# A change to a kernel

A Trainium2 kernel in raw Bass. Each change is traced through the code before it is run; then its result is given, and at the end why.

## The inputs

From the reference program:

~~~python
kernel_name = 'mk_prb_d1_jaxref_r8_40f429'
~~~

The reference program's inputs, by name, type and shape:

~~~text
L0_attn_x: float32 [4, 512, 128]
L0_attn_Wq: float32 [128, 128]
L0_attn_bq: float32 [128]
L0_attn_Wk: float32 [128, 128]
L0_attn_bk: float32 [128]
L0_attn_Wv: float32 [128, 128]
L0_attn_bv: float32 [128]
L0_attn_Wo: float32 [128, 128]
L0_attn_bo: float32 [128]
L0_ffn_w_ln1: float32 [128]
L0_ffn_w_ln2: float32 [128]
L0_ffn_W_kvd: float32 [128, 32]
L0_ffn_W_qd: float32 [128, 32]
L0_ffn_W_ku: float32 [32, 64]
L0_ffn_W_qu: float32 [32, 64]
L0_ffn_W_vu: float32 [32, 128]
L0_ffn_W_ropeq: float32 [32, 64]
L0_ffn_W_ropek: float32 [128, 64]
L0_ffn_W_o: float32 [128, 128]
L0_ffn_Wg_s: float32 [128, 128]
L0_ffn_Wu_s: float32 [128, 128]
L0_ffn_Wd_s: float32 [128, 128]
L0_ffn_Wg_r: float32 [7, 128, 128]
L0_ffn_Wu_r: float32 [7, 128, 128]
L0_ffn_Wd_r: float32 [7, 128, 128]
L0_ffn_W_router: float32 [128, 7]
L0_ffn_routing_bias: float32 [7]
~~~

## The kernel

This version passes the check below. Parts that the changes do not touch are left out, as marked.

~~~python
from contextlib import ExitStack
import numpy as np
import concourse.bass as bass
from concourse import mybir
F32 = mybir.dt.float32
BF16 = mybir.dt.bfloat16
U32 = mybir.dt.uint32
ALU = mybir.AluOpType
ACT = mybir.ActivationFunctionType
AX = mybir.AxisListType
P = 128
B = 4
S = 512
D = 128
H = 16
HD = 8
HH = HD // 2
LAT = D // 4
NT = S // P
TILES = B * NT
CHUNK = 16
DIL = 3
PAIR = 2 * CHUNK
LPH_CHUNKS = -(-S // (DIL * CHUNK))
LPH_PAIRS = -(-LPH_CHUNKS // 2)
LOCAL_PAIRS = S // PAIR
PAIRS = LOCAL_PAIRS + DIL * LPH_PAIRS
SX = LPH_CHUNKS * CHUNK * DIL
X = H // 2
VX = 2 * HD + 2
ER = 7
NE = ER + 1
LN_EPS = 1e-5
RMS_EPS = 1e-5
SCALE = float(HD) ** -0.5
NEG = -1e30
TERMS = 6
STORES = ((slice(0, 3), slice(3, 5), slice(5, 6)), (slice(1, 6, 2), slice(0, 5, 4), slice(2, 3)))
SLOT = 64
SHIFT_ROW = TERMS * HD
STACK_ROWS = SHIFT_ROW + 2
FILL = SLOT - SHIFT_ROW
P_RING = 2
PT_RING = 1
KD_PARTS = 4
OUTPUT_AT = 3
WARM = {("WF",): 14, ("XT", 0, 1): 8, ("MA", 0, 0): 6}
def columns(widths):
    at, found = 0, {}
    for name, width in widths:
        found[name] = slice(at, at + width)
        at += width
    return found, at
WIDE, WIDE_END = columns([(n, D) for n in ("Wq", "Wk", "Wv", "Wo")] + [("W_ropek", H * HH), ("W_o", D), ("W_router", ER)]
                         + [(n, 1) for n in ("bq", "bk", "bv", "w_ln1", "w_ln2")])
LATS, LAT_END = columns([("W_kvd", D), ("W_qd", D), ("W_ku", H * HH), ("W_qu", H * HH), ("W_ropeq", H * HH),
                         ("W_vu", D)])
BANKS = {"A": 2, "B": 3, "M": 2}
def local_units():
    units = []
    for first in range(0, PAIRS, 8):
        pairs = range(first, min(first + 8, PAIRS))
        runs = []
        for n, p in enumerate(pairs):
# ... lines 65 to 78 left out
LUNITS = local_units()
NLU = len(LUNITS)
LOCAL_UNITS = LOCAL_PAIRS // 8
QUADS = -(-PAIRS // 4)
LOCAL_QUADS = LOCAL_PAIRS // 4
SEGMENTS = ((0, LOCAL_QUADS), (LOCAL_QUADS, QUADS))
def pair_tokens(pair):
    if pair < LOCAL_PAIRS:
        return PAIR * pair, 1, PAIR
    r, n = divmod(pair - LOCAL_PAIRS, LPH_PAIRS)
    return r + DIL * PAIR * n, DIL, min(PAIR, (LPH_CHUNKS - 2 * n) * CHUNK)
GROUP_ORDER = [0, 1, 2, 3]
LEAD = 2
def score_units():
    units = []
    for g in GROUP_ORDER:
        for i in reversed(range(NT)):
            n = S // ((i + 1) * P)
            units += [(i, list(range(h, min(h + n, 4 * g + 4)))) for h in range(4 * g, 4 * g + 4, n)]
    return units
UNITS = score_units()
PER_GROUP = len(UNITS) // (H // 4)
def exp_units(g, j):
    n = max(1, 512 // (S - j * P))
    return [list(range(h, h + n)) for h in range(4 * g, 4 * g + 4, n)]
SPREAD = {
    "scores": [(-0.425, 4.13)],
    "local": [(-0.415, 0.151), (0.682, 1.537), (1.566, 2.55), (2.462, 3.111)],
    "project": [(-0.241, 0.196), (0.2, 1.358), (1.405, 2.134)],
    "stacks": [(-0.922, -0.922), (0.514, 0.514), (1.48, 1.48), (2.141, 2.141)],
    "values": [(-2.253, -2.253), (0.262, 0.262), (1.367, 1.367), (3.099, 3.099)],
    "norm": [(1.467, 1.901), (2.152, 2.731), (3.484, 3.677), (4.411, 4.977)],
    "experts": [(3.974, 5.368)],
    "statistics": [(-1.535, -1.535)],
}
def merged(*parts):
    keyed = [(lo + (hi - lo) * (k + 0.5) / len(one), n, k, step)
             for n, (one, lo, hi) in enumerate(parts) for k, step in enumerate(one)]
    return [step for x in sorted(keyed, key=lambda x: x[:3]) for step in (x[3] if isinstance(x[3], list) else [x[3]])]
def plan():
    def project(b):
        return [("LN", b), ("XT", b, 0), ("LK", b), ("LQ", b)] + [("LV", b, n) for n in range(-(-QUADS // 4))] + [("XT", b, 1), ("MA", b, 0), ("MB", b, 0),
                ("MA", b, 1), ("MB", b, 1)]
    def scores():
        groups = [(b, g) for b in range(B) for g in GROUP_ORDER]
        found, shift, late = [], [], []
        for n in range(len(groups) + LEAD):
            here = groups[n] if n < len(groups) else None
            back = groups[n - LEAD] if n >= LEAD else None
            exps = [("E",) + back + (j, u) for j in range(NT) for u in range(len(exp_units(back[1], j)))] if back else []
            for k in range(PER_GROUP):
                unit = []
                if here:
                    unit.append(("S", here[0], PER_GROUP * GROUP_ORDER.index(here[1]) + k))
                if back:
                    unit.append(exps[k])
                found.append(unit + late + (shift if k == 1 else []))
                late = []
                if back and (k + 1 == PER_GROUP or exps[k + 1][3] != exps[k][3]):
                    late = [("PV",) + exps[k][1:4]]
                if back and k == OUTPUT_AT and n > LEAD:
                    done = groups[n - LEAD - 1]
                    found.append([("Y",) + done])
                    if done[1] == GROUP_ORDER[-1]:
                        found += [[("YT", done[0])], [("X1", done[0])]]
            shift = [("SHIFT",) + here] if here else []
        b = B - 1
        return found + [late, [("Y", b, GROUP_ORDER[-1])], [("YT", b)], [("X1", b)]]
    def norm(b):
        return [("R2", b), ("R3", b), ("X2T", b), ("ROUTE", b), ("PICK", b)]
    def local(b):
        steps = [("VD", b, 0)]
        for k in range(NLU + 1):
            if k < NLU:
                steps.append(("LS", b, k))
            if k == NLU - 1:
                steps += [("KD", b + 1, n) for n in range(KD_PARTS)] if b + 1 < B else [("WX",)]
            if k:
                steps.append(("LO", b, k - 1))
                if k == LOCAL_UNITS:
                    steps.append(("VD", b, 1))
            if k < NLU:
                steps += [("LR", b, k), ("PT", b, k)]
            if k:
                steps.append(("LT", b, k - 1))
        return steps + [("LW", b)]
    def experts(batches):
        moe = [(c, e) for c in batches for e in range(NE)]
        steps = []
        for n in range(len(moe) + 1):
            if n < len(moe):
                steps.append(("GU",) + moe[n])
            if n:
                steps.append(("DOWN",) + moe[n - 1])
        return steps
    first = project(0)
    lead = [step for step in first if step == ("XT", 0, 1) or step[0] in ("MA", "MB")]
    steps = first[:1] + [("WF",)] + lead + [("ST", 0)]
    steps += [step for step in first[1:] if step not in lead] + [("KD", 0, n) for n in range(KD_PARTS)]
    at = SPREAD
    lists = [(experts(range(B)), *at["experts"][0]), (scores(), *at["scores"][0])]
    for b in range(B):
        lists += [(local(b), *at["local"][b]),
                  (norm(b), *at["norm"][b]), ([("ST", b)] if b else [], *at["stacks"][b]),
                  ([("MV", b)], *at["values"][b])]
    for b in range(1, B):
        lists.append(([("STATS", 1)] * (b == 1) + project(b), *at["project"][b - 1]))
    lists.append(([("STATS", 0)], *at["statistics"][0]))
    steps += merged(*lists)
    at = {step: n for n, step in enumerate(steps)}
    assert all(at["PICK", b] < at["DOWN", b, 1] and at["X1", b] < at["R2", b] for b in range(B))
    return steps
def bank_uses(step):
    kind = step[0]
    if kind in ("S", "LS", "DOWN"):
        return [("A", step)]
    if kind == "E":
        return [("B", step)]
    if kind == "GU":
        return [("B", step + (m,)) for m in range(2)]
    if kind in ("WF", "XT", "LQ", "LK", "MA", "MB", "MV", "SHIFT", "Y", "YT", "X1", "LV", "PT", "LO", "LT", "LW",
                "X2T", "ROUTE"):
        return [("M", step)]
    return []
class Ring:
    def __init__(self, steps, name):
        uses = [use for step in steps for ring, use in bank_uses(step) if ring == name]
        self.bank = {use: n % BANKS[name] for n, use in enumerate(uses)}
        self.count = {use: n // BANKS[name] + 1 for n, use in enumerate(uses)}
def numbers(steps, kinds):
    return {s: n + 1 for n, s in enumerate([s for s in steps if s[0] in kinds])}
def as_bf16(a):
    bits = np.ascontiguousarray(a, np.float32).view(np.uint32).astype(np.uint64)
    return ((bits + 0x7FFF + ((bits >> 16) & 1)) >> 16).astype(np.uint16)
def halves(square):
    return np.tile(np.concatenate([square[0:SLOT], square[SLOT:]], axis=1), (2, 1))
# ... lines 215 to 235 left out
def build(nc, io, out):
    steps = plan()
# ... lines 238 to 246 left out
    with ExitStack() as ctx:
        def sb(name, shape, dt=F32):
            return ctx.enter_context(nc.sbuf_tensor(name, shape, dt))
        def psum(name, shape):
            return ctx.enter_context(nc.psum_tensor(name, shape, F32))
        def sem(name):
            return ctx.enter_context(nc.semaphore(name))
# ... lines 254 to 287 left out
        qT = sb("qT", [P, SX])
        kT = sb("kT", [P, SX])
        q_part = sb("q_part", [P, 2, PAIRS, PAIR])
        k_part = sb("k_part", [P, 2, PAIRS * CHUNK])
        head_mask = sb("head_mask", [P, X])
        k_diag = sb("k_diag", [P, 2, X, PAIRS * CHUNK])
# ... lines 294 to 302 left out
        rot = sb("rot", [P, 2, S])
        parts = sb("parts", [P, 2, 3, S], BF16)
        rest = sb("rest", [P, S])
        turned = [p_loc] + [rest] * (B - 1)
# ... lines 307 to 321 left out
        hid = [late[:, GATE0 + S * (n + 2):GATE0 + S * (n + 3)] for n in range(2)]
        weighted = [q_part[:, n].rearrange("p a n -> p (a n)")[:, 0:S].rearrange("p (i d) -> p i d", i=NT) for n in range(2)]
        rt = sb("rt", [P, 6, NT, 8])
        rt_idx = sb("rt_idx", [P, NT, 8], U32)
        rt_sum = sb("rt_sum", [P, 2, NT])
        expert_w = sb("expert_w", [P, TILES, 8])
        parts_dram = nc.dram_tensor("parts_dram", [2, 2, 2, SLOT, H // 2 * S], BF16, kind="Internal").ap()
        v_dram = nc.dram_tensor("v_dram", [B, P, X, QUADS, VX], F32, kind="Internal").ap()
        rows_dram = io["c_rows"].bitcast(BF16)
        x_in = [sem(f"x_in{b}") for b in range(B)]
        eye_in, masks_in, rope_in = sem("eye_in"), sem("masks_in"), sem("rope_in")
        wide_in, lat_in = sem("wide_in"), sem("lat_in")
        late_in = sem("late_in")
        experts_in = sem("experts_in")
        k_ones_in = [sem(f"k_ones_in{i}") for i in range(2)]
        k_diag_by_dve, k_diag_by_act = sem("k_diag_by_dve"), sem("k_diag_by_act")
        heads_in = sem("heads_in")
        k_part_ready, q_part_ready = sem("k_part_ready"), sem("q_part_ready")
        v_out, v_diag_in = sem("v_out"), sem("v_diag_in")
        v_zeroed, v_rows_set = sem("v_zeroed"), sem("v_rows_set")
        parts_out = [sem(f"parts_out{side}") for side in range(2)]
        rows_out = sem("rows_out")
        stacks_in = [sem(f"stacks_in{i}") for i in range(2)]
        shift_in = [sem(f"shift_in{g}") for g in range(H // 4)]
        out_done = sem("out_done")
        set_up = sem("set_up")
# ... lines 348 to 359 left out
        rot_ready = sem("rot_ready")
# ... lines 361 to 368 left out
        v_step, g_step = sem("v_step"), sem("g_step")
        def view(tile, *dims):
            return bass.AP(tile.tensor, tile.offset, [list(tile.ap[0])] + [list(d) for d in dims])
        def bank_of(use):
            ring, i, _ = where[use]
            return banks[ring][i]
        def p_of(n):
            return p_mla[(n - 1) % P_RING]
        def loc_no(step):
            return NLU * step[1] + step[2]
        def loc_step(kind, t):
            return (kind, t // NLU, t % NLU)
        def loc_rows(step):
            return min(P, PAIR * len(LUNITS[step[2]][0]))
        def loc_tiles(step):
            return -(-len(LUNITS[step[2]][0]) // 4)
        def wait_full(eng, use):
            ring, i, n = where[use]
            eng.wait_ge(full[ring][i], n)
        def wait_drained(eng, use):
            ring, i, n = where[use]
            eng.wait_ge(drained[ring][i], n)
        def wait_free(eng, use):
            ring, i, n = where[use]
            if n > 1:
                eng.wait_ge(drained[ring][i], n - 1)
        def full_by(ins, use):
            ins.then_inc(full[where[use][0]][where[use][1]], 1)
        def drained_by(ins, use):
            ins.then_inc(drained[where[use][0]][where[use][1]], 1)
        PV_PER_B = NT * (H // 4)
        STACK_IN = 16 * 2
        SHIFT_IN = 16 * 2
        block = ctx.enter_context(nc.Block())
        @block.sync
        def _(sp):
            xv = io["x"].rearrange("b (i p) d -> p b i d", p=P)
            def load_x(b):
                sp.dma_start(x[:, b * NT:(b + 1) * NT, :], xv[:, b]).then_inc(x_in[b], 16)
# ... lines 408 to 413 left out
            for b in range(1, B):
                load_x(b)
            sp.dma_start(on_all[:], io["on_all"].broadcast_to((P, D + ER))).then_inc(late_in, 16)
            sp.dma_start(expert_ids[:], io["c_experts"]).then_inc(late_in, 16)
            sp.dma_start(head_mask[:], io["c_heads"]).then_inc(heads_in, 16)
            for n in range(2):
                for side in range(2):
# ... lines 421 to 426 left out
            for step in steps:
# ... lines 428 to 432 left out
                if kind == "VD":
                    i0, i1 = SEGMENTS[step[2]]
                    sp.wait_ge(v_out, 16 * (b + 1))
                    if step[2]:
                        wait_full(sp, ("LO", b, LOCAL_UNITS - 1))
                    elif b:
                        wait_full(sp, ("LO", b - 1, NLU - 1))
                    else:
                        sp.wait_ge(v_zeroed, 1)
                    for g in range(X):
                        sp.dma_start(v_diag[CHUNK * g:CHUNK * g + CHUNK, g, :, 0:i1 - i0, :].rearrange("k q i c -> k q (i c)"),
                                     v_dram[b, :, g, i0:i1, :].rearrange("(q k) i c -> k q (i c)", k=CHUNK)).then_inc(v_diag_in, 16)
                if kind == "MB":
                    side = step[2]
                    if b >= 2:
                        sp.wait_ge(stacks_in[b % 2], STACK_IN * (b // 2))
                    for part in range(3):
# ... lines 450 to 455 left out
                        for hp in range(2):
                            to = parts_dram[b % 2, side, hp, 0:SHIFT_ROW, :].rearrange("(t d) (a n) -> (d a) t n", d=HD, n=S)
                            sp.dma_start(to[:, terms, :], parts[hp::2, side, part:part + 1, :]
                                         .broadcast_to((SLOT, nt, S))).then_inc(parts_out[side], 16)
                if kind == "ST":
                    if b >= 2:
# ... lines 462 to 464 left out
                    for side in range(2):
# ... lines 466 to 468 left out
                        sp.dma_start(dst[0:SLOT + SHIFT_ROW].rearrange("p a n -> p (a n)"),
                                     src[0:SLOT + SHIFT_ROW, :]).then_inc(stacks_in[b % 2], 16)
                if kind == "SHIFT":
                    _, b, g = step
# ... lines 473 to 477 left out
                if kind == "WX":
                    wait_full(sp, ("LS", B - 1, NLU - 1))
                    for n, name in enumerate(("Wg", "Wu", "Wd")):
                        sp.dma_start(w_exp[:, 0, n, :], io[name + "_s"]).then_inc(experts_in, 16)
# ... lines 482 to 488 left out
        def _(pool):
            own = [0]
            def link(ins):
                own[0] += 1
                ins.then_inc(g_step, 1)
                pool.wait_ge(g_step, own[0])
            def root(n, batches, rows=2):
                c = slice(batches[0] * NT, (batches[-1] + 1) * NT)
                pool.wait_ge(sqrt_in, n)
                nc.gpsimd.tensor_tensor(nrm[:, 6:6 + rows, c], nrm[:, 4:4 + rows, c], half[:, 0:rows, c],
                                        ALU.pow).then_inc(sqrt_out, 1)
                pool.wait_ge(sqrt_out, n)
            link(nc.gpsimd.memset(half[:], 0.5))
            link(nc.gpsimd.memset(k_part[:], 0.0))
            link(nc.gpsimd.memset(q_part[:], 0.0))
            nc.gpsimd.memset(v_rows[:], 1.0).then_inc(v_rows_set, 1)
            pool.wait_ge(v_rows_set, 1)
            root(1, range(1))
            nc.gpsimd.memset(pT_loc[:], 0.0).then_inc(pT_cleared, 1)
            pool.wait_ge(pT_cleared, 1)
            for step in steps:
                if step == ("STATS", 0):
                    root(2, range(1, B))
                if step[0] == "LN":
                    b = step[1]
                    tb = slice(b * NT, (b + 1) * NT)
                    pool.wait_ge(xn_ready, b + 1)
                    if b:
                        wait_full(pool, ("XT", b - 1, 1))
                        link(nc.gpsimd.tensor_tensor(xr[:], xn[:, tb, :],
                                                     nrm[:, 3, tb].unsqueeze(2).broadcast_to((P, NT, D)), ALU.mult))
                        pool.sem_inc(xr_ready, 1)
                    pool.wait_ge(late_in, 16 * 2)
                    link(nc.gpsimd.tensor_tensor(x[:, tb, :], x[:, tb, :],
                                                 bo_all.unsqueeze(1).broadcast_to((P, NT, D)), ALU.add))
                    pool.sem_inc(bias_added, 1)
                if step[0] == "LK":
                    b = step[1]
                    wait_drained(pool, step)
                    if b:
                        pool.wait_ge(k_diag_by_act, b * KD_PARTS)
                        pool.wait_ge(k_diag_by_dve, b * KD_PARTS)
                    else:
                        pool.wait_ge(tails_ready, 1)
                    for top in range(2):
                        rows = slice(SLOT * top, SLOT * top + SLOT)
                        for par in range(2):
                            to = k_part[rows, par ^ top]
                            n = LPH_PAIRS - (par if LPH_CHUNKS % 2 else 0)
                            link(nc.gpsimd.tensor_copy(to[:, 0:S // 2].rearrange("p (n k) -> p n k", k=CHUNK),
                                                       view(kT[rows, CHUNK * par:], (PAIR, LOCAL_PAIRS), (1, CHUNK))))
                            link(nc.gpsimd.tensor_copy(
                                view(to[:, S // 2:], (CHUNK * LPH_PAIRS, DIL), (CHUNK, n), (1, CHUNK)),
                                view(kT[rows, DIL * CHUNK * par:], (1, DIL), (DIL * PAIR, n), (DIL, CHUNK))))
                    pool.sem_inc(k_part_ready, 1)
                if step[0] == "KD":
                    _, b, n = step
                    if n == 0:
                        wait_drained(pool, ("LQ", b))
                        if b:
                            wait_full(pool, ("LS", b - 1, NLU - 1))
                    top, par = divmod(n, 2)
                    rows = slice(SLOT * top, SLOT * top + SLOT)
                    to, col = q_part[rows, par ^ top], CHUNK * par
                    m = LPH_PAIRS - (par if LPH_CHUNKS % 2 else 0)
                    link(nc.gpsimd.tensor_copy(view(to[:, 0:1, col:], (PAIR, LOCAL_PAIRS), (1, CHUNK)),
                                               view(qT[rows, CHUNK * par:], (PAIR, LOCAL_PAIRS), (1, CHUNK))))
                    nc.gpsimd.tensor_copy(
                        view(to[:, LOCAL_PAIRS:, col:], (PAIR * LPH_PAIRS, DIL), (PAIR, m), (1, CHUNK)),
                        view(qT[rows, DIL * CHUNK * par:], (1, DIL), (DIL * PAIR, m), (DIL, CHUNK))).then_inc(q_part_ready, 1)
                    pool.wait_ge(q_part_ready, KD_PARTS * b + n + 1)
                if step[0] == "R2":
                    b = step[1]
                    tb = slice(b * NT, (b + 1) * NT)
                    root(b + 3, [b], 1)
                    wait_drained(pool, ("X1", b))
                    wait_drained(pool, ("LW", b))
                    link(nc.gpsimd.tensor_tensor(x[:, tb, :], x[:, tb, :], x1[:], ALU.add))
                    pool.sem_inc(summed, 1)
                if step == ("MB", 0, 0):
                    pool.wait_ge(rounded[0], 1)
                    nc.gpsimd.tensor_tensor(rest[:], rot[:, 0, :], parts[:, 0, 0, :], ALU.subtract).then_inc(rest_ready, 1)
                    pool.wait_ge(rounded[0], 2)
                    pool.wait_ge(rest_ready, 1)
                    nc.gpsimd.tensor_tensor(parts[:, 0, 2, :], rest[:], parts[:, 0, 1, :],
                                            ALU.subtract).then_inc(split_ready, 1)
                    pool.wait_ge(split_ready, 1)
                if step[0] == "DOWN":
                    _, c, e = step
                    tb = slice(c * NT, (c + 1) * NT)
                    if e == 0:
                        pool.wait_ge(summed, c + 1)
                    wait_drained(pool, step)
                    link(nc.gpsimd.tensor_tensor(x[:, tb, :], x[:, tb, :], weighted[down_no[step] % 2], ALU.add))
                    pool.sem_inc(added, 1)
                if step[0] == "MB" and step[1] > 0:
                    _, b, side = step
                    n = 2 * b + side + 1
                    pool.wait_ge(rot_ready, n)
                    pool.wait_ge(split_ready, n - 1)
                    if side == 0:
                        pool.wait_ge(parts_out[0], 16 * 6 * b)
                        pool.wait_ge(parts_out[1], 16 * 6 * b)
                    whole = rot[:, side, :]
                    hi, mid, lo = (parts[:, side, t, :] for t in range(3))
                    link(nc.gpsimd.tensor_copy(hi, whole))
                    link(nc.gpsimd.tensor_tensor(rest[:], whole, hi, ALU.subtract))
                    link(nc.gpsimd.tensor_copy(mid, rest[:]))
                    nc.gpsimd.tensor_tensor(lo, rest[:], mid, ALU.subtract).then_inc(split_ready, 1)
                    pool.wait_ge(split_ready, n)
        @block.scalar
        def _(act):
            nc.scalar.memzero(v_diag[:].rearrange("p x q i c -> p (x q i c)")).then_inc(v_zeroed, 1)
            act.wait_ge(wide_in, 16)
            def drain(use, dst, src, bias=None, scale=None):
                wait_full(act, use)
                if bias is None and scale is None:
                    ins = nc.scalar.copy(dst, src)
                elif bias is None:
                    ins = nc.scalar.activation(dst, src, ACT.Copy, scale=scale)
                else:
                    ins = nc.scalar.activation(dst, src, ACT.Identity, bias=bias)
                drained_by(ins, use)
            for step in steps:
                kind, b = step[0], step[1] if len(step) > 1 else 0
                bank = bank_of(step) if step in where else None
                if kind == "XT":
                    dst = xrT[:, b, :] if step[2] else xnT[:, b % 2, 0:S]
                    drain(step, dst, bank[:], scale=cols[:, 3:4] if step[2] else None)
                elif kind == "LQ":
                    if b:
                        act.wait_ge(q_part_ready, KD_PARTS * b)
                    drain(step, qT[:, 0:S], bank[:], bias=cols[:, 0:1])
                elif kind == "LK":
                    if b:
                        act.wait_ge(k_part_ready, b)
                    drain(step, kT[:, 0:S], bank[:], bias=cols[:, 1:2])
                elif kind == "LV":
                    n = step[2]
                    if n == 0 and b:
                        act.wait_ge(v_out, 16 * b)
                    elif n == 0:
                        act.wait_ge(v_rows_set, 1)
                    i1 = min(4 * n + 4, QUADS)
                    rows = slice(0, PAIR * (PAIRS - 4 * (i1 - 1)) if i1 == QUADS and PAIRS % 4 else P)
                    drain(step, v_rows[rows, :, 4 * n:i1, 1:VX - 1].rearrange("p x i c -> p i x c"),
                          bank[rows, 0:D * (i1 - 4 * n)].rearrange("p (i x c) -> p i x c", x=X, c=2 * HD))
                elif kind == "KD":
                    _, b, n = step
                    if n == 0:
                        act.wait_ge(heads_in, 16)
                        act.wait_ge(k_part_ready, b + 1)
                        if b:
                            wait_full(act, ("LS", b - 1, NLU - 1))
                    x = KD_PARTS + n
                    nc.scalar.activation(k_diag[:, :, x, :], k_part[:], ACT.Copy,
                                         scale=head_mask[:, x:x + 1]).then_inc(k_diag_by_act, 1)
                elif kind == "MV":
                    if b >= 2:
                        act.wait_ge(pv_done, PV_PER_B * (b - 1))
                    if b < 2:
                        act.wait_ge(ones_set, 2)
                    drain(step, v_mla[:, b % 2, :, :, 0:HD], bank[:].rearrange("p (i h d) -> p i h d", i=NT, h=H))
                elif step == ("MB", 0, 0):
                    act.wait_ge(rot_ready, 1)
                    nc.scalar.copy(parts[:, 0, 0, :], rot[:, 0, :]).then_inc(rounded[0], 1)
                    act.wait_ge(rest_ready, 1)
                    nc.scalar.copy(parts[:, 0, 1, :], rest[:]).then_inc(rounded[0], 1)
# ... lines 657 to 713 left out
                elif kind == "DOWN":
# ... lines 715 to 719 left out
                    else:
                        wait_full(act, ("LS", B - 1, NLU - 1))
                    if e == 0:
                        act.wait_ge(picked, c + 1)
# ... lines 724 to 732 left out
        def _(dve):
            own = [0]
            def link(ins):
                own[0] += 1
                ins.then_inc(v_step, 1)
                dve.wait_ge(v_step, own[0])
            def begin_statistics(batches):
# ... lines 740 to 750 left out
                link(nc.vector.reciprocal(nrm[:, 2, c], nrm[:, 4, c]))
                nc.vector.tensor_tensor(nrm[:, 5, c], mv[:, c, 1], nrm[:, 2, c], ALU.mult).then_inc(sqrt_in, 1)
            def end_statistics(batches, n):
                c = slice(batches[0] * NT, (batches[-1] + 1) * NT)
                dve.wait_ge(sqrt_out, n)
                link(nc.vector.reciprocal(nrm[:, 2, c], nrm[:, 6, c]))
                link(nc.vector.tensor_scalar(nrm[:, 1, c], nrm[:, 7, c], RMS_EPS, None, ALU.add))
                link(nc.vector.reciprocal(nrm[:, 3, c], nrm[:, 1, c]))
# ... lines 759 to 766 left out
            for step in steps:
# ... lines 768 to 770 left out
                if step == ("LK", 0):
# ... lines 772 to 774 left out
                    nc.vector.tensor_scalar(qT[:, S:], attnT[:, S:], cols[:, 0:1], None,
                                            ALU.add).then_inc(tails_ready, 1)
                    nc.vector.memset(s_loc[:], 0.0).then_inc(ones_set, 1)
                    nc.vector.memset(v_mla[:, :, :, :, HD:], 1.0).then_inc(ones_set, 1)
# ... lines 779 to 800 left out
                elif kind == "LN":
# ... lines 802 to 808 left out
                    for t in range(b * NT, b * NT + NT):
                        last = nc.vector.tensor_scalar(xn[:, t, :], x[:, t, :], mv[:, t, 0:1], nrm[:, 2, t:t + 1],
                                                       ALU.subtract, ALU.mult)
                    last.then_inc(xn_ready, 1)
                elif kind in ("MA", "MB"):
                    side, which = step[2], int(kind == "MB")
                    if b and which == 0:
                        dve.wait_ge(split_ready, 2 * (b - 1) + side + 1)
                    if which and (b or side):
                        dve.wait_ge(rot_ready, 2 * b + side)
                    if which and b:
                        dve.wait_ge(split_ready, 2 * b + side)
                    dve.wait_ge(rope_in, 16)
                    wait_full(dve, step)
                    dst = turned[b][:] if which else rot[:, side, :]
                    drained_by(nc.vector.tensor_tensor(dst, bank[:], rope[:, which, :], ALU.mult), step)
                    if which:
                        wait_drained(dve, step)
                        nc.vector.tensor_tensor(rot[:, side, :], rot[:, side, :], turned[b][:], ALU.add).then_inc(rot_ready, 1)
                    if step == ("MB", 0, 1):
                        left = turned[0]
                        dve.wait_ge(rot_ready, 2)
                        nc.vector.tensor_copy(parts[:, 1, 0, :], rot[:, 1, :]).then_inc(rounded[1], 1)
                        dve.wait_ge(rounded[1], 1)
                        link(nc.vector.tensor_tensor(left[:], rot[:, 1, :], parts[:, 1, 0, :], ALU.subtract))
                        nc.vector.tensor_copy(parts[:, 1, 1, :], left[:]).then_inc(rounded[1], 1)
                        dve.wait_ge(rounded[1], 2)
                        dve.wait_ge(split_ready, 1)
                        nc.vector.tensor_tensor(parts[:, 1, 2, :], left[:], parts[:, 1, 1, :],
                                                ALU.subtract).then_inc(split_ready, 1)
                elif kind == "KD":
                    n = step[2]
                    if n == 0:
                        dve.wait_ge(heads_in, 16)
                        dve.wait_ge(k_part_ready, b + 1)
                        if b:
                            wait_full(dve, ("LS", b - 1, NLU - 1))
                    nc.vector.tensor_scalar(k_diag[:, :, n, :], k_part[:], head_mask[:, n:n + 1], None,
                                            ALU.mult).then_inc(k_diag_by_dve, 1)
                elif kind == "S":
                    i, heads = UNITS[step[2]]
                    w = (i + 1) * P
                    wait_full(dve, step)
                    src = bank[:, 0:w * len(heads)].rearrange("p (h k) -> p h k", k=w)
                    g, m = heads[0] // 4, heads[0] % 4
                    if i >= 2:
# ... lines 855 to 858 left out
                        drained_by(nc.vector.tensor_tensor_reduce(differences[:, 0:w], masked16[:, S - w:],
                                                                  bank[:, 0:w], -1.0, -NEG, ALU.add, ALU.min, dst), step)
                    else:
                        dst = neg_max[:, g, m:m + len(heads), i]
# ... lines 863 to 954 left out
                elif kind == "PICK":
# ... lines 956 to 970 left out
                    for n in range(2):
                        link(nc.vector.tensor_tensor(rt[:, 4 + n, :, :], rt[:, 0, :, n:n + 1].broadcast_to((P, NT, 8)),
                                                     expert_ids[:].unsqueeze(1).broadcast_to((P, NT, 8)), ALU.is_equal))
                        link(nc.vector.tensor_tensor(rt[:, 4 + n, :, :], rt[:, 4 + n, :, :],
                                                     rt[:, 2, :, n:n + 1].broadcast_to((P, NT, 8)), ALU.mult))
                    nc.vector.tensor_tensor(expert_w[:, tb, :], rt[:, 4, :, :], rt[:, 5, :, :], ALU.add).then_inc(picked, 1)
                    dve.wait_ge(picked, b + 1)
                elif kind == "GU":
# ... lines 979 to 992 left out
        def _(pe):
            pe.wait_ge(set_up, 1)
            pe.wait_ge(eye_in, 16)
            def half_of(h):
                return slice(SLOT * (h // 8), SLOT * (h // 8) + SLOT)
            def maxima_matmul(step, n):
                b, (i, heads) = step[1], UNITS[step[2]]
                h, w = heads[n], (i + 1) * P
                rows = slice(half_of(h).start, half_of(h).start + SHIFT_ROW)
                return nc.tensor.matmul(bank_of(step)[:, n * w:(n + 1) * w],
                                        q_stack[b % 2][rows, h % 8, i * P:(i + 1) * P],
                                        k_stack[b % 2][rows, h % 8, 0:w], start=n == 0, stop=i >= 2,
                                        skip_group_check=True)
            def maxima_mask(step, n, low):
                i, heads = UNITS[step[2]]
                w = (i + 1) * P
                return nc.tensor.matmul(bank_of(step)[:, (n + 1) * w - P + low * SLOT:(n + 1) * w],
                                        half_eye[half_of(heads[n]), low, :],
                                        half_causal[half_of(heads[n]), low, low * SLOT:], start=False, stop=True,
                                        skip_group_check=True)
            def exp_matmul(step, m):
                _, b, g, j, u = step
                h, w = exp_units(g, j)[u][m], S - j * P
                rows = slice(half_of(h).start, half_of(h).start + STACK_ROWS)
                nc.tensor.matmul(bank_of(step)[:, m * w:(m + 1) * w], k_stack[b % 2][rows, h % 8, j * P:(j + 1) * P],
                                 q_stack[b % 2][rows, h % 8, j * P:], start=m == 0, stop=False, skip_group_check=True)
            def exp_mask(step, m, low):
                _, b, g, j, u = step
                w = S - j * P
                return nc.tensor.matmul(bank_of(step)[:, m * w:m * w + SLOT * (low + 1)],
                                        half_eye[half_of(4 * g), low, :],
                                        half_causalT[half_of(4 * g), low, 0:SLOT * (low + 1)],
                                        start=False, stop=True, skip_group_check=True)
            for step in steps:
# ... lines 1027 to 1048 left out
                elif kind in ("LQ", "LK"):
                    pe.wait_ge(wide_in, 16)
                    wait_drained(pe, ("XT", b, 0))
                    full_by(nc.tensor.matmul(bank[:], w_attn[:, int(kind == "LK"), :], xnT[:, b % 2, 0:S], start=True,
                                             stop=True), step)
                elif kind in ("MA", "MB"):
                    wait_drained(pe, ("WF",))
                    wait_drained(pe, ("XT", b, 1))
                    full_by(nc.tensor.matmul(bank[:], w_mla[:, step[2], int(kind == "MB")].rearrange("p d a e -> p (d a e)"), xrT[:, b, :], start=True,
                                             stop=True), step)
                elif kind == "MV":
                    wait_drained(pe, ("XT", b, 1))
                    wait_drained(pe, ("WF",))
                    for i in range(NT):
                        last = nc.tensor.matmul(bank[:, i * D:(i + 1) * D], xrT[:, b, i * P:(i + 1) * P], w_mla_v[:],
                                                start=True, stop=True)
                    full_by(last, step)
                elif kind == "S":
                    if step[2] == 0:
                        pe.wait_ge(stacks_in[b % 2], STACK_IN * (b // 2 + 1))
                    if step not in waits_for_e:
                        for n in range(len(UNITS[step[2]][1])):
                            last = maxima_matmul(step, n)
# ... lines 1072 to 1130 left out
                elif kind == "LV":
                    for pair in range(16 * step[2], min(16 * step[2] + 16, PAIRS)):
                        first, stp, n = pair_tokens(pair)
                        j, c = pair % 4, D * (pair // 4 % 4)
                        last = nc.tensor.matmul(bank[PAIR * j:PAIR * j + n, c:c + D].rearrange("p (x g d) -> p x g d", x=X, g=2),
                                                xnT[:, b % 2, first:first + stp * (n - 1) + 1:stp],
                                                w_attn[:, 2, :].rearrange("p (g x d) -> p x g d", g=2, x=X),
                                                start=True, stop=True, skip_group_check=True)
                    full_by(last, step)
                elif kind == "LS":
                    if step[2] == 0:
                        pe.wait_ge(k_diag_by_dve, KD_PARTS * (b + 1))
                        pe.wait_ge(k_diag_by_act, KD_PARTS * (b + 1))
                        pe.wait_ge(q_part_ready, KD_PARTS * (b + 1))
                    pairs = LUNITS[step[2]][0]
                    for t in range(loc_tiles(step)):
                        for a in range(2):
                            for j, pair in enumerate(pairs[4 * t:4 * t + 4]):
                                c = 2 * P * t + P * a
                                last = nc.tensor.matmul(bank[PAIR * j:PAIR * j + PAIR, c:c + P], q_part[:, a, pair, :],
                                                        k_diag[:, a, :, CHUNK * pair:CHUNK * pair + CHUNK],
                                                        start=True, stop=True, skip_group_check=True)
                    full_by(last, step)
# ... lines 1154 to 1183 left out
                elif kind == "LW":
                    wait_drained(pe, ("LT", b, NLU - 1))
                    for i in range(NT):
                        last = nc.tensor.matmul(bank[:, i * D:(i + 1) * D], attnT[:, i * P:(i + 1) * P], w_attn[:, 3, :],
# ... lines 1188 to 1212 left out
_TURNED = ("Wq", "Wk", "Wv", "Wo", "W_kvd", "W_qd")
_NAMES = ["L0_attn_" + n for n in ("x", "Wq", "bq", "Wk", "bk", "Wv", "bv", "Wo", "bo")] + ["L0_ffn_" + n for n in (
    "w_ln1", "w_ln2", "W_kvd", "W_qd", "W_ku", "W_qu", "W_vu", "W_ropeq", "W_ropek", "W_o", "Wg_s", "Wu_s", "Wd_s",
    "Wg_r", "Wu_r", "Wd_r", "W_router", "routing_bias")]
def kernel(**inputs):
# ... lines 1218 to 1232 left out
    for name, a in laid.items():
        arrays[f"in_{name}"] = a
        io[name] = nc.dram_tensor(f"in_{name}", a.shape, _mybir.dt.from_np(a.dtype), kind="ExternalInput").ap()
    out = nc.dram_tensor("out_0", (B, S, D), _mybir.dt.float32, kind="ExternalOutput").ap()
# ... lines 1237 to 1240 left out
~~~

## The check

Each version is built for the chip and then run in the instruction-level simulator with its race detector on. The run must end, and the outputs must be finite and agree with the reference within bounds. A version can fail by a data race, a semaphore race, a deadlock, NaN or inf, wrong values, a read of memory that it has not written, or a refusal by the build. The simulator fills memory that was never written with NaN and refuses most reads of bytes that still belong to an earlier tile.

## Change 1, to the kernel above

~~~diff
--- before.py
+++ after.py
@@ -44,7 +44,7 @@
 PT_RING = 1
 KD_PARTS = 4
 OUTPUT_AT = 3
-WARM = {("WF",): 14, ("XT", 0, 1): 8, ("MA", 0, 0): 6}
+WARM = {("WF",): 6}
 def columns(widths):
     at, found = 0, {}
     for name, width in widths:
@@ -103,12 +103,13 @@
     return [list(range(h, h + n)) for h in range(4 * g, 4 * g + 4, n)]
 SPREAD = {
     "scores": [(-0.425, 4.13)],
-    "local": [(-0.415, 0.151), (0.682, 1.537), (1.566, 2.55), (2.462, 3.111)],
-    "project": [(-0.241, 0.196), (0.2, 1.358), (1.405, 2.134)],
-    "stacks": [(-0.922, -0.922), (0.514, 0.514), (1.48, 1.48), (2.141, 2.141)],
+    "local": [(-0.415, 0.151), (0.5, 1.4), (1.5, 2.45), (2.4, 3.1)],
+    "project": [(-0.241, 0.196), (0.62, 1.35), (1.52, 2.2)],
+    "stacks": [(-0.922, -0.922), (0.514, 0.514), (1.48, 1.48), (2.3, 2.3)],
     "values": [(-2.253, -2.253), (0.262, 0.262), (1.367, 1.367), (3.099, 3.099)],
     "norm": [(1.467, 1.901), (2.152, 2.731), (3.484, 3.677), (4.411, 4.977)],
     "experts": [(3.974, 5.368)],
+    "spreads": [(0.2, 0.55), (0.95, 1.62), (1.85, 2.5)],
     "statistics": [(-1.535, -1.535)],
 }
 def merged(*parts):
@@ -151,8 +152,8 @@
         for k in range(NLU + 1):
             if k < NLU:
                 steps.append(("LS", b, k))
-            if k == NLU - 1:
-                steps += [("KD", b + 1, n) for n in range(KD_PARTS)] if b + 1 < B else [("WX",)]
+            if k == NLU - 1 and b + 1 == B:
+                steps.append(("WX",))
             if k:
                 steps.append(("LO", b, k - 1))
                 if k == LOCAL_UNITS:
@@ -162,6 +163,13 @@
             if k:
                 steps.append(("LT", b, k - 1))
         return steps + [("LW", b)]
+    def spreads(b):
+        steps = []
+        for k in range(NLU):
+            steps.append(("KU", b, k))
+            if k in (LOCAL_UNITS - 1, NLU - 1):
+                steps.append(("QD", b, int(k == NLU - 1)))
+        return steps
     def experts(batches):
         moe = [(c, e) for c in batches for e in range(NE)]
         steps = []
@@ -174,7 +182,8 @@
     first = project(0)
     lead = [step for step in first if step == ("XT", 0, 1) or step[0] in ("MA", "MB")]
     steps = first[:1] + [("WF",)] + lead + [("ST", 0)]
-    steps += [step for step in first[1:] if step not in lead] + [("KD", 0, n) for n in range(KD_PARTS)]
+    steps += [step for step in first[1:] if step not in lead]
+    steps += [("KD", 0, n) for n in range(KD_PARTS)] + [("QD", 0, n) for n in range(2)]
     at = SPREAD
     lists = [(experts(range(B)), *at["experts"][0]), (scores(), *at["scores"][0])]
     for b in range(B):
@@ -183,10 +192,16 @@
                   ([("MV", b)], *at["values"][b])]
     for b in range(1, B):
         lists.append(([("STATS", 1)] * (b == 1) + project(b), *at["project"][b - 1]))
+        lists.append((spreads(b), *at["spreads"][b - 1]))
     lists.append(([("STATS", 0)], *at["statistics"][0]))
     steps += merged(*lists)
     at = {step: n for n, step in enumerate(steps)}
     assert all(at["PICK", b] < at["DOWN", b, 1] and at["X1", b] < at["R2", b] for b in range(B))
+    assert all(at["LQ", b] < at["KU", b, 0] and at["LS", b - 1, k] < at["KU", b, k] < at["LS", b, k]
+               for b in range(1, B) for k in range(NLU))
+    assert all(at["LS", b - 1, (LOCAL_UNITS - 1, NLU - 1)[n]] < at["QD", b, n] < at["LS", b, (0, LOCAL_UNITS)[n]]
+               for b in range(1, B) for n in range(2))
+    assert all(at["KU", b - 1, NLU - 1] < at["LK", b] and at["QD", b - 1, 1] < at["LQ", b] for b in range(2, B))
     return steps
 def bank_uses(step):
     kind = step[0]
@@ -335,6 +350,7 @@
         experts_in = sem("experts_in")
         k_ones_in = [sem(f"k_ones_in{i}") for i in range(2)]
         k_diag_by_dve, k_diag_by_act = sem("k_diag_by_dve"), sem("k_diag_by_act")
+        k_diag_by_pool = sem("k_diag_by_pool")
         heads_in = sem("heads_in")
         k_part_ready, q_part_ready = sem("k_part_ready"), sem("q_part_ready")
         v_out, v_diag_in = sem("v_out"), sem("v_diag_in")
@@ -526,8 +542,10 @@
                     b = step[1]
                     wait_drained(pool, step)
                     if b:
-                        pool.wait_ge(k_diag_by_act, b * KD_PARTS)
-                        pool.wait_ge(k_diag_by_dve, b * KD_PARTS)
+                        pool.wait_ge(k_diag_by_act, KD_PARTS)
+                        pool.wait_ge(k_diag_by_dve, KD_PARTS)
+                        if b > 1:
+                            pool.wait_ge(k_diag_by_pool, NLU * (b - 1))
                     else:
                         pool.wait_ge(tails_ready, 1)
                     for top in range(2):
@@ -541,22 +559,43 @@
                                 view(to[:, S // 2:], (CHUNK * LPH_PAIRS, DIL), (CHUNK, n), (1, CHUNK)),
                                 view(kT[rows, DIL * CHUNK * par:], (1, DIL), (DIL * PAIR, n), (DIL, CHUNK))))
                     pool.sem_inc(k_part_ready, 1)
-                if step[0] == "KD":
-                    _, b, n = step
-                    if n == 0:
+                if step[0] == "KU":
+                    _, b, k = step
+                    wait_full(pool, ("LS", b - 1, k))
+                    if k == 0:
+                        pool.wait_ge(heads_in, 16)
+                        pool.wait_ge(k_part_ready, b + 1)
+                    pairs = LUNITS[k][0]
+                    c = slice(CHUNK * pairs[0], CHUNK * (pairs[-1] + 1))
+                    w = c.stop - c.start
+                    for a in range(2):
+                        ins = nc.gpsimd.tensor_tensor(k_diag[:, a, :, c],
+                                                      k_part[:, a, c].unsqueeze(1).broadcast_to((P, X, w)),
+                                                      head_mask[:].unsqueeze(2).broadcast_to((P, X, w)), ALU.mult)
+                        if a == 0:
+                            link(ins)
+                    ins.then_inc(k_diag_by_pool, 1)
+                    pool.wait_ge(k_diag_by_pool, NLU * (b - 1) + k + 1)
+                if step[0] == "QD":
+                    _, b, dilated = step
+                    if not dilated:
                         wait_drained(pool, ("LQ", b))
-                        if b:
-                            wait_full(pool, ("LS", b - 1, NLU - 1))
-                    top, par = divmod(n, 2)
-                    rows = slice(SLOT * top, SLOT * top + SLOT)
-                    to, col = q_part[rows, par ^ top], CHUNK * par
-                    m = LPH_PAIRS - (par if LPH_CHUNKS % 2 else 0)
-                    link(nc.gpsimd.tensor_copy(view(to[:, 0:1, col:], (PAIR, LOCAL_PAIRS), (1, CHUNK)),
-                                               view(qT[rows, CHUNK * par:], (PAIR, LOCAL_PAIRS), (1, CHUNK))))
-                    nc.gpsimd.tensor_copy(
-                        view(to[:, LOCAL_PAIRS:, col:], (PAIR * LPH_PAIRS, DIL), (PAIR, m), (1, CHUNK)),
-                        view(qT[rows, DIL * CHUNK * par:], (1, DIL), (DIL * PAIR, m), (DIL, CHUNK))).then_inc(q_part_ready, 1)
-                    pool.wait_ge(q_part_ready, KD_PARTS * b + n + 1)
+                    if b:
+                        wait_full(pool, ("LS", b - 1, NLU - 1 if dilated else LOCAL_UNITS - 1))
+                    for top in range(2):
+                        for par in range(2):
+                            rows = slice(SLOT * top, SLOT * top + SLOT)
+                            to, col = q_part[rows, par ^ top], CHUNK * par
+                            m = LPH_PAIRS - (par if LPH_CHUNKS % 2 else 0)
+                            if dilated:
+                                ins = nc.gpsimd.tensor_copy(
+                                    view(to[:, LOCAL_PAIRS:, col:], (PAIR * LPH_PAIRS, DIL), (PAIR, m), (1, CHUNK)),
+                                    view(qT[rows, DIL * CHUNK * par:], (1, DIL), (DIL * PAIR, m), (DIL, CHUNK)))
+                            else:
+                                ins = nc.gpsimd.tensor_copy(view(to[:, 0:1, col:], (PAIR, LOCAL_PAIRS), (1, CHUNK)),
+                                                            view(qT[rows, CHUNK * par:], (PAIR, LOCAL_PAIRS), (1, CHUNK)))
+                            link(ins)
+                    pool.sem_inc(q_part_ready, 1)
                 if step[0] == "R2":
                     b = step[1]
                     tb = slice(b * NT, (b + 1) * NT)
@@ -584,12 +623,15 @@
                 if step[0] == "MB" and step[1] > 0:
                     _, b, side = step
                     n = 2 * b + side + 1
-                    pool.wait_ge(rot_ready, n)
+                    whole = rot[:, side, :]
+                    wait_drained(pool, ("MA", b, side))
+                    wait_drained(pool, step)
+                    link(nc.gpsimd.tensor_tensor(whole, whole, turned[b][:], ALU.add))
+                    pool.sem_inc(rot_ready, 1)
                     pool.wait_ge(split_ready, n - 1)
                     if side == 0:
                         pool.wait_ge(parts_out[0], 16 * 6 * b)
                         pool.wait_ge(parts_out[1], 16 * 6 * b)
-                    whole = rot[:, side, :]
                     hi, mid, lo = (parts[:, side, t, :] for t in range(3))
                     link(nc.gpsimd.tensor_copy(hi, whole))
                     link(nc.gpsimd.tensor_tensor(rest[:], whole, hi, ALU.subtract))
@@ -617,7 +659,7 @@
                     drain(step, dst, bank[:], scale=cols[:, 3:4] if step[2] else None)
                 elif kind == "LQ":
                     if b:
-                        act.wait_ge(q_part_ready, KD_PARTS * b)
+                        act.wait_ge(q_part_ready, 2 * b)
                     drain(step, qT[:, 0:S], bank[:], bias=cols[:, 0:1])
                 elif kind == "LK":
                     if b:
@@ -637,9 +679,7 @@
                     _, b, n = step
                     if n == 0:
                         act.wait_ge(heads_in, 16)
-                        act.wait_ge(k_part_ready, b + 1)
-                        if b:
-                            wait_full(act, ("LS", b - 1, NLU - 1))
+                        act.wait_ge(k_part_ready, 1)
                     x = KD_PARTS + n
                     nc.scalar.activation(k_diag[:, :, x, :], k_part[:], ACT.Copy,
                                          scale=head_mask[:, x:x + 1]).then_inc(k_diag_by_act, 1)
@@ -822,7 +862,7 @@
                     wait_full(dve, step)
                     dst = turned[b][:] if which else rot[:, side, :]
                     drained_by(nc.vector.tensor_tensor(dst, bank[:], rope[:, which, :], ALU.mult), step)
-                    if which:
+                    if which and b == 0:
                         wait_drained(dve, step)
                         nc.vector.tensor_tensor(rot[:, side, :], rot[:, side, :], turned[b][:], ALU.add).then_inc(rot_ready, 1)
                     if step == ("MB", 0, 1):
@@ -840,9 +880,7 @@
                     n = step[2]
                     if n == 0:
                         dve.wait_ge(heads_in, 16)
-                        dve.wait_ge(k_part_ready, b + 1)
-                        if b:
-                            wait_full(dve, ("LS", b - 1, NLU - 1))
+                        dve.wait_ge(k_part_ready, 1)
                     nc.vector.tensor_scalar(k_diag[:, :, n, :], k_part[:], head_mask[:, n:n + 1], None,
                                             ALU.mult).then_inc(k_diag_by_dve, 1)
                 elif kind == "S":
@@ -1138,10 +1176,13 @@
                                                 start=True, stop=True, skip_group_check=True)
                     full_by(last, step)
                 elif kind == "LS":
-                    if step[2] == 0:
-                        pe.wait_ge(k_diag_by_dve, KD_PARTS * (b + 1))
-                        pe.wait_ge(k_diag_by_act, KD_PARTS * (b + 1))
-                        pe.wait_ge(q_part_ready, KD_PARTS * (b + 1))
+                    if b:
+                        pe.wait_ge(k_diag_by_pool, NLU * (b - 1) + step[2] + 1)
+                    elif step[2] == 0:
+                        pe.wait_ge(k_diag_by_dve, KD_PARTS)
+                        pe.wait_ge(k_diag_by_act, KD_PARTS)
+                    if step[2] in (0, LOCAL_UNITS):
+                        pe.wait_ge(q_part_ready, 2 * b + (2 if step[2] else 1))
                     pairs = LUNITS[step[2]][0]
                     for t in range(loc_tiles(step)):
                         for a in range(2):
~~~

### Trace

1. The diff, hunk by hunk.
- `WARM` keeps one key, `("WF",): 6`.
- `SPREAD`: local, project and stacks positions move, and `spreads` is added.
- `local`: `KD` for b+1 goes, and `WX` stays for b=3. A new `spreads(b)` yields `KU` and `QD`. Batch 0 gains two `QD`. Four sets of asserts arrive.
- New semaphore `k_diag_by_pool`.
- Pool `LK` waits change. Pool `KD` is replaced by `KU` (k_diag by columns) and `QD` (q_part, local then dilated).
- Pool `MB` for b>0 now adds `turned` into `rot` and raises `rot_ready`.
- ACT `LQ` waits `2 * b`, and ACT/DVE `KD` become batch-0 only.
- DVE keeps the rot add only for b=0.
- PE `LS` waits are per unit.

2. Constants. LPH_CHUNKS=11, LPH_PAIRS=6, LOCAL_PAIRS=16, PAIRS=34, QUADS=9, LOCAL_UNITS=2. `local_units` is partly left out; its loop `range(0, PAIRS, 8)` shows groups 0-7, 8-15, 16-23, 24-31, 32-33, so NLU=5 if each group gives one unit.

3. Do the asserts hold? `local` has 28 steps (29 for b=3). LS indices are 1, 4, 9, 15, 20.
- LS b0: -.385, -.324, -.223, -.102, -.001.
- LS b1 (.032143 per step): .548, .645, .805, .998, 1.159.
- LS b2 (.033929): 1.551, 1.653, 1.822, 2.026, 2.196.
- LS b3 (.024138): 2.436, 2.509, 2.629, 2.774, 2.895.

`spreads` has 7 steps: KU0, KU1, QD0, KU2, KU3, KU4, QD1.
- b1: .225, .275, .325, .375, .425, .475, .525.
- b2: .998, 1.094, 1.189, 1.285, 1.381, 1.476, 1.572.
- b3: 1.896, 1.989, 2.082, 2.175, 2.268, 2.361, 2.454.

`project` has 12 steps, 13 for b=1. LK/LQ: -.123/-.090, .772/.833, 1.662/1.718.

Tightest pairs: KU(3,4) 2.361 after LS(2,4) 2.196; QD(2,1) 1.572 before LQ(3) 1.718; KU(2,4) 1.476 before LK(3) 1.662; QD(3,1) 2.454 before LS(3,2) 2.629; QD(1,0) .325 before LS(1,0) .548. Every assert is true.

4. Do other moved steps keep their order? MB(2,1) is at 1.320 before ST(2) 1.48; MB(3,1) at 2.172 before ST(3) 2.3. Scores run 18 blocks over 4.555, so batch 1's last PV falls near 2.11, before ST(3), and S(3,0) near 2.61, after it. LV ends at 1.015 and 1.888, ahead of VD(2,0) 1.517 and VD(3,0) 2.412. The b2/b3 locals overlap: LO(2,4) 2.365 and LT(2,4) 2.399 precede VD(3,0) 2.412, and LW(2) 2.433 precedes LS(3,0) 2.436 and the first LT(3). XT(2,1) 1.076 precedes MV(2) 1.367. R2 falls after LW for each batch. These orders stand.

5. k_diag. Can `KU` overwrite columns still being read? `wait_full(pool, ("LS", b - 1, k))` covers the readers of unit k. Unit k reads columns `CHUNK*pair`: k=0 0..127, k=2 256..383, k=4 512..543. `c` gives exactly these, w=128 or 32. LS(b-1,k+1) may run at the same time on other columns, so no byte is shared. The existing ACT and DVE KD also write interleaved slices with nothing between them. Batch 0's KD writes precede LS(0,0), and LK(1) also waits 4 and 4. The inc on a=1 follows a linked a=0. Counts: (1,0) 1, (1,4) 5, (2,0) 6, (3,4) 15; PE waits `NLU*(b-1)+k+1`, the same numbers. All eight heads and both halves are written.

6. Operands of `KU`: in0 [P,8 step 0,w], in1 [P,8,w step 0], output [P,8,w], fp32, all SBUF, on Pool. Broadcast operands already occur in Pool's LN code. The product is k_part times mask, as KD computes. `head_mask` is awaited by heads_in, k_part by Pool's own linked LK.

7. k_part and kT. LK(2) rewrites k_part: `k_diag_by_pool >= 5`, met by KU(1,4) earlier. LK(1) waits only batch 0's KD, its only readers so far. ACT's LK drain still waits `k_part_ready >= b` before writing kT.

8. q_part. QD local writes pairs 0..15, which units 0 and 1 read; it waits LS(b-1,1). Dilated pairs 16..33 wait LS(b-1,4). Four copies each, same rows, `par ^ top` and m (6, or 5 for par 1) as before, so the zeroed slots stay untouched. Each copy is linked, then `sem_inc`. Values: QD(0,0)=1, QD(0,1)=2, QD(3,0)=7, QD(3,1)=8. LS waits 2b+1 at unit 0 and 2b+2 at unit 2, matching. qT overwrite by LQ(b) waits 2b, both QD of b-1. Dilated QD drops the LQ wait but follows the local one on Pool, which has it. `weighted` aliases q_part; ACT waits LS(B-1,NLU-1), after every QD. Closed.

9. rot and rest. At MB(1,0) Pool waits drained MA(1,0) and MB(1,0), so DVE's writes of rot[:,0] and rest are complete. `link` separates the add from the split, as the Trainium skill's GPSIMD reference requires between the Q7 cores. Next DVE write of rest, MB(1,1), waits rot_ready>=3 and split_ready>=3, so Pool has finished reading and rewriting rest. MA(2,0) waits split_ready>=3 before overwriting rot[:,0]; MA(2,1) waits 4. Pool's new add reads rest before the `split_ready n-1` wait, but the DVE write already followed that split.

10. Is `rot_ready` a semaphore race with two producers? DVE raises 1 and 2; its MB(1,0) waits rot_ready>=2 before the multiply whose drain Pool waits for, so Pool's 3 comes after. Pool then raises 3..8 alone. Removed `pool.wait_ge(rot_ready, n)` is replaced by Pool doing the add itself.

11. Cycle? KU/QD waits name LS(b-1), LK, LQ, all earlier in the list by step 3; LS waits KU/QD earlier. Pool's MB waits on MA/MB drains, which wait on Pool only for its earlier steps. Every new wait points backwards or to the same step's PE/DVE part, so no cycle forms.

12. Unseen: the PE code that uses `WARM` (in the omitted step lines), other waits in left-out blocks that could count KD, and aliases in lines 307 to 321. Nothing printed depends on KD for b>0: ACT and DVE counts are now 4, and all printed waits on them ask for 4. SBUF does not grow; one semaphore is added.

13. Weighing. No printed fault was found. The riskiest new access is Pool writing k_diag columns while PE still works through the previous batch; `wait_full(pool, ("LS", b - 1, k))` with exact column ranges closes it. The forecast is a pass, with residual risk in the omitted lines.

Verdict before the run: it passes the check (chance of passing: 86 in 100).

### Result

The version passed the check.

## Why change 1 passed

A near version deadlocked:

~~~text
DeadlockException: Deadlock detected!
simulate(): machine quiescent with 13 timeline(s) still parked — deadlock:
  Core 0: PL waits for an instruction of its own.
  Core 0: PL is stuck at I-488 (TensorCopy, kernel.py:555): k_diag_by_pool (Sem115) is 2 and must be >= 5. PL I-508 (TensorTensor, kernel.py:571) would add 1, but comes 10 instructions after this wait, on the same engine; 12 more instructions would add to it.
[cut]
~~~

From that version to this one:

~~~diff
--- before.py
+++ after.py
@@ -104,11 +104,11 @@
 SPREAD = {
     "scores": [(-0.425, 4.13)],
-    "local": [(-0.415, 0.151), (0.682, 1.537), (1.566, 2.55), (2.462, 3.111)],
-    "project": [(-0.241, 0.196), (0.2, 1.358), (1.405, 2.134)],
-    "stacks": [(-0.922, -0.922), (0.514, 0.514), (1.48, 1.48), (2.141, 2.141)],
+    "local": [(-0.415, 0.151), (0.5, 1.4), (1.5, 2.45), (2.4, 3.1)],
+    "project": [(-0.241, 0.196), (0.62, 1.35), (1.52, 2.2)],
+    "stacks": [(-0.922, -0.922), (0.514, 0.514), (1.48, 1.48), (2.3, 2.3)],
     "values": [(-2.253, -2.253), (0.262, 0.262), (1.367, 1.367), (3.099, 3.099)],
     "norm": [(1.467, 1.901), (2.152, 2.731), (3.484, 3.677), (4.411, 4.977)],
     "experts": [(3.974, 5.368)],
-    "spreads": [(0.3, 0.65), (1.57, 1.62), (2.47, 2.52)],
+    "spreads": [(0.2, 0.55), (0.95, 1.62), (1.85, 2.5)],
     "statistics": [(-1.535, -1.535)],
 }
@@ -202,4 +202,5 @@
     assert all(at["LS", b - 1, (LOCAL_UNITS - 1, NLU - 1)[n]] < at["QD", b, n] < at["LS", b, (0, LOCAL_UNITS)[n]]
                for b in range(1, B) for n in range(2))
+    assert all(at["KU", b - 1, NLU - 1] < at["LK", b] and at["QD", b - 1, 1] < at["LQ", b] for b in range(2, B))
     return steps
 def bank_uses(step):
~~~

The place most easily broken is Pool's `LK` for b=2, which runs `pool.wait_ge(k_diag_by_pool, NLU * (b - 1))`, a wait for 5. Only Pool's own `KU` steps raise that semaphore, so all five of batch 1 must stand before LK(2) in Pool's program.

With `"spreads": [(0.2, 0.55), ...` and project `(0.62, 1.35)`, KU(1,4) sits at 0.475 and LK(2) at 0.772. KU(2,4) at 1.476 likewise precedes LK(3) at 1.662. The added assert `at["KU", b - 1, NLU - 1] < at["LK", b]` checks both when the plan is made.

In the near version, spreads began `(0.3, 0.65)` and project for b=2 was `(0.2, 1.358)`. LK(2) then fell at 0.441, between KU(1,1) at 0.375 and KU(1,2) at 0.475. Two units were done, which is the message's "is 2 and must be >= 5". The missing increments, the first at I-508, lay behind the wait on the same engine, so Pool could never reach them. The rule comes from the code and the message: an engine cannot pass a wait whose increments come later in its own stream.

The data side holds because `wait_full(pool, ("LS", b - 1, k))` precedes each `KU`, whose slice covers only unit k's columns.

On a chip. No chip run of this version is shown, and a pass in the simulator leaves that open.

The trace in hindsight. The forecast was right. Steps 3 and 7 decide it: the asserts hold, and LK(2)'s wait for 5 is "met by KU(1,4) earlier" (0.475 against 0.772).
Step 3, "Tightest pairs", leaves out LQ(2) 0.833 to KU(2,0) 0.998, a gap of 0.165, while listing one of 0.223.
Step 4, "last PV falls near 2.11" and "S(3,0) near 2.61", ignores the Y, YT and X1 entries. With 223 entries the values are 2.016 and 2.547; the order around ST(3) at 2.3 stands.
Step 1, "Four sets of asserts arrive", miscounts: the diff adds three assert statements.
Step 9 says that the GPSIMD reference requires the `link` between the add and the split. That page asks for a wait where an instruction reads partitions that a different Q7 core wrote, and here both instructions cover the same 128 partitions, so each core reads only what it wrote itself. The `link` is present in the code, and the step's ordering stands.
Steps 2 and 12 rested on left-out lines: one unit per group of eight pairs, the `WARM` code and the aliases. The message's `>= 5` confirms NLU=5, and the pass settles the rest for the simulator only.

To carry over. When work that an engine later waits for is moved onto that same engine, place every such increment before the wait in its program order. Recompute this from the schedule's positions, batch by batch, or assert it in the plan.
